# A change to a kernel

A Trainium2 kernel in raw Bass. Each change is traced through the code before it is run; then its result is given, and at the end why.

## The inputs

The reference program's inputs, by name, type and shape:

~~~text
x: float32 [32, 112, 256]
ctx_768: float32 [32, 375, 192]
L0_xattn_Wq: float32 [256, 1024]
L0_xattn_Wkv: float32 [192, 2048]
L0_xattn_Wproj: float32 [1024, 256]
L0_xattn_bproj: float32 [256]
L0_ffn_gate_w: float32 [256, 8]
L0_ffn_gate_up_w: float32 [8, 256, 1024]
L0_ffn_down_w: float32 [8, 512, 256]
~~~

## The kernel

This version passes the check below. Parts that the changes do not touch are left out, as marked.

~~~python
from contextlib import ExitStack
import numpy as np
import concourse.bass as bass
from concourse import mybir
from concourse.alu_op_type import AluOpType as ALU
F32 = mybir.dt.float32
F32R = mybir.dt.float32r
BF16 = mybir.dt.bfloat16
I32 = mybir.dt.int32
U32 = mybir.dt.uint32
ACT = mybir.ActivationFunctionType
AX = mybir.AxisListType
B, LQ, C = 32, 112, 256
LKV, CTX = 375, 192
H, DK = 16, 64
HD = H * DK
P = 128
NP = B // 2
KT, KR = 3, LKV // 3
LKE = LKV + 1
NJ = HD // P
HB = H // 2
HP = H // 2
HALF = HP // 2
NS = 4
# ... lines 26 to 28 left out
E, FF = 8, 512
TOK = B * LQ
CAP = TOK // P * P
assert CAP == TOK
STRIDE = CAP + P
NT = (2 * TOK + E * (P - 1)) // P
# ... lines 35 to 40 stand in the diff
    if odd:
        second = [("K", 2 * s + 1), ("q", s)] if s < 3 else [("q", s)]
    else:
        second = [("K", 2 * s + 1), ("q", HALF + s)] if s < 3 else [("xT", 0)]
# ... lines 45 to 47 left out
    return [(odd, s, part, kind, a) for part, items in enumerate((first, second, third)) for kind, a in items]
PAIR = [it for odd in (0, 1) for s in range(NS) for it in ahead(odd, s)]
assert len(PAIR) % 2 == 0 and [it[3] for it in PAIR[-2:]] == ["q", "V"]
# ... lines 51 to 53 left out
assert len(START) % 2 == 0
# ... lines 55 to 57 left out
class Ahead:
    def __init__(self, i):
        self.items = START if i is None else LAST if isinstance(i, int) and i == NP - 1 else PAIR
        k = 0 if i is None else i
        base = 0 if i is None else 1
        self.first = i is None
        self.n0 = base * len(START) + k * len(PAIR)
        self.split0 = base * n_split(START) + k * n_split(PAIR)
        self.v0 = base * (len(START) - n_split(START)) + k * (len(PAIR) - n_split(PAIR))
        self.bank0 = base * len(START) % 2
    def at(self, odd, step):
        return [[k for k, it in enumerate(self.items) if it[:3] == (odd, step, part)] for part in range(3)]
    def find(self, odd, kind, a):
        return [k for k, it in enumerate(self.items) if (it[0], it[3], it[4]) == (odd, kind, a)][0]
# ... lines 72 to 79 left out
    def split_in_pair_before(self, odd, kind, a):
        k = [n for n, it in enumerate(PAIR) if (it[0], it[3], it[4]) == (odd, kind, a)][0]
        return self.split0 - n_split(PAIR[k + 1:])
def known(v):
    return isinstance(v, int)
def there(v, end):
    return not known(v) or 0 <= v < end
def over_pairs(eng, body, first=1, end=NP - 1, tail=True):
    for i in range(first):
        body(i)
    with eng.Fori(first, end) as i:
        body(i)
    for i in range(end, NP):
        body(i)
# ... lines 94 to 101 stand in the diff
    return t[b] if known(b) else t[bass.ds(b, 1)].rearrange("o q c -> (o q) c")
def attention_and_experts(nc, x, ctx_in, Wq, Wkv, Wproj, bproj, gate_w, gate_up_w, down_w, out):
    tokens = out[0:TOK, :].rearrange("(b q) c -> b q c", q=LQ)
    bins = nc.dram_tensor("bins", [E * STRIDE + IDLE * P, W], F32).ap()
    with ExitStack() as stack:
        base = (nc.sbuf_base + 63) // 64 * 64
        size = (nc.sbuf_usable_end - base) // 64 * 64 - 64
        stack.enter_context(nc.sbuf_tensor("arena", [P, size // 4], F32))
        place = {"at": base + 64}
        def sb(name, shape, dt):
            bytes_ = int(np.prod(shape[1:])) * (2 if dt == BF16 else 4)
            t = nc.alloc_sbuf_tensor_at(name, shape, dt, offset=place["at"])
            place["at"] += (bytes_ + 31) // 32 * 32
            assert place["at"] <= base + size, name
            return t
        def sem(name):
            return stack.enter_context(nc.semaphore(name))
        ident = sb("ident", [P, P], F32)
        before = sb("before", [LQ, LQ], BF16)
        ones = sb("ones", [LQ, P], BF16)
        iota_e = sb("iota_e", [P, E], F32)
# ... lines 123 to 133 stand in the diff
        wgu_at = place["at"]
        raw = sb("raw", [P, 2, 2 * 2 * FF], F32)
        shared_from = place["at"]
        WqH = sb("WqH", [P, 2, HD], F32R)
        WqL = sb("WqL", [P, 2, HD], F32R)
        WkvH = sb("WkvH", [P, 2 * HD], F32R)
# ... lines 140 to 149 stand in the diff
        q_l = sb("q_l", [P, NJ, 2 * LQ], F32R)
        V = sb("V", [KR, KT, HD], F32)
# ... lines 152 to 158 stand in the diff
        bias = sb("bias", [LQ, C], F32)
        neg_max = sb("neg_max", [LQ, 4], F32)
        row_sum = sb("row_sum", [LQ, 2, HB], F32)
        inv_sum = sb("inv_sum", [LQ, HB], F32)
        inv_wide = sb("inv_wide", [LQ, HB * DK], F32)
        inv_rows = sb("inv_rows", [P, HALF * LQ], F32)
# ... lines 165 to 173 stand in the diff
        x_res = sb("x_res", [LQ, 2, C], F32)
# ... lines 175 to 181 stand in the diff
        minus_half = sb("minus_half", [LQ, 2], F32)
        hnT = sb("hnT", [P, 2, LQ], F32)
        neg_top = sb("neg_top", [LQ, 1], F32)
        gates = sb("gates", [LQ, E], F32)
# ... lines 186 to 189 left out
        chosen = sb("chosen", [LQ, E], BF16)
        bin_at = sb("bin_at", [LQ, E], F32)
        picked = sb("picked", [LQ, 2, E], F32)
        rank2 = sb("rank2", [LQ, 2], F32)
# ... lines 194 to 202 stand in the diff
        h_in = sb("h_in", [P, 4, W], F32)
        hT_h = sb("hT_h", [P, 2, 2, P], F32R)
        hT_l = sb("hT_l", [P, 2, 2, P], F32R)
        silu = sb("silu", [P, FF], F32)
        hid = sb("hid", [P, FF], F32)
        hidT = sb("hidT", [P, FJ, P], F32)
        y_out = sb("y_out", [P, 2, C], F32)
        assert place["at"] <= wd_at
        place["at"] = wd_at
        Wd = sb("Wd", [P, E, FJ, C], F32)
        place["at"] = scratch_at
# ... lines 214 to 218 left out
        t_te = sb("t_te", [P, NT, E], F32)
        t_tc = sb("t_tc", [P, NT, E], F32)
        e_of = sb("e_of", [P, NT], F32)
        prev = sb("prev", [P, NT], F32)
        within = sb("within", [P, NT], F32)
# ... lines 224 to 229 left out
        consts = sem("consts")
# ... lines 231 to 240 left out
        scores_made, max_done, exp_done = sem("scores_made"), sem("max_done"), sem("exp_done")
# ... lines 242 to 255 left out
        counts_made, binat_done, running_done = sem("counts_made"), sem("binat_done"), sem("running_done")
        picked_done, rank_done, row_done = sem("picked_done"), sem("rank_done"), sem("row_done")
        tsum_done, tinv_done = sem("tsum_done"), sem("tinv_done")
        hn_twin = sem("hn_twin")
# ... lines 260 to 279 stand in the diff
        @block.sync
        def _(sp):
            assert shared_from == wgu_at + 4 * 2 * 2 * 2 * FF
            def load_y(b, slot):
                cols = ctx_in[b:b + 1] if known(b) else ctx_in[bass.ds(b, 1)]
                cols = cols.rearrange("o c n -> (o c) n")
                sp.dma_start(y_sb[:, slot, 0, :], cols[0:P]).then_inc(y_in[slot], 16)
                sp.dma_start(y_sb[0:CT, slot, 1, :], cols[P:CTX]).then_inc(y_in[slot], 16)
                sp.dma_start(y_sb[CT:P, slot, 1, :], cols[P:CTX]).then_inc(y_in[slot], 16)
# ... lines 289 to 294 stand in the diff
            load_x(0)
            sp.dma_start(raw[0:CT, 1, :], Wkv[P:CTX, :]).then_inc(raw_in[1], 16)
            sp.dma_start(raw[CT:P, 1, :], Wkv[P:CTX, :]).then_inc(raw_in[1], 16)
            load_y(1, 1)
            sp.dma_start(gw[:], gate_w.rearrange("(k p) e -> p k e", p=P)).then_inc(small_in, 16)
            sp.dma_start(bias[:], bproj.rearrange("(o c) -> o c", o=1).to_broadcast([LQ, C])).then_inc(small_in, 16)
# ... lines 301 to 306 left out
            load_y(2, 0)
            sp.wait_ge(xn_done, 2)
            load_x(1)
            sp.wait_ge(y_lo, 2)
# ... lines 311 to 327 stand in the diff
                        if not known(b) or b >= 2:
                            sp.wait_ge(xb_done, b - 1)
                        sp.dma_start(x_res[:, odd, :], dram_at(x, b)).then_inc(xres_in[odd], 16)
                    if there(b - 1, B):
                        sp.wait_ge(x2_done, b)
                        sp.dma_start(dram_at(tokens, b - 1), x2[:, 1 - odd, :]).then_inc(x2_out[1 - odd], 16)
                    if not known(i) or i + 2 < NP:
# ... lines 335 to 337 left out
                    if odd and (not known(i) or i + 2 < NP):
                        sp.wait_ge(xn_done, 2 * (i + 2))
                        load_x(i + 2)
                    if known(i) and i == NP - 1 and odd:
                        sp.wait_ge(made, a.made(a.find(0, "q", 7)))
                        load_expert(sp, 1)
# ... lines 344 to 355 stand in the diff
            sp.wait_ge(x2_out[0], 16 * NP)
# ... lines 357 to 365 stand in the diff
                sp.dma_start(h_in[:, slot, :], bins[bass.ds(r, P), :]).then_inc(h_in_ld[slot], 16)
            for t in range(3):
                load_rows(t, t)
            def four_tiles(i):
                for k in range(4):
                    t = 4 * i + k
                    if there(t + 3, NT):
# ... lines 373 to 377 left out
            for k in range(2):
                sp.wait_ge(y_store[k], 16 * ((NT + 1 - k) // 2))
        @block.gpsimd
        def _(pool):
            pool.memset(pad_rows[:], 0.0).then_inc(consts, 1)
            pool.iota(dest[:], [[0, 2]], base=0, channel_multiplier=1,
                      allow_small_or_imprecise_dtypes=True).then_inc(consts, 1)
            pool.memset(ident[:], 0.0).then_inc(consts, 1)
            pool.memset(before[:], 1.0).then_inc(consts, 1)
            pool.memset(ones[:], 1.0).then_inc(consts, 1)
            pool.memset(le_mask[:], 1.0).then_inc(consts, 1)
            pool.memset(minus_half[:], -0.5).then_inc(consts, 1)
            pool.memset(running[:], 0.0).then_inc(consts, 1)
            pool.memset(tile_expert[:], 0).then_inc(consts, 1)
            for t in (yA_h, yA_l, yB):
                pool.memset(t[:, :, LKV:LKE].bitcast(F32), 0.0).then_inc(consts, 1)
            pool.iota(iota_e[:], [[1, E]], base=0, channel_multiplier=0,
                      allow_small_or_imprecise_dtypes=True).then_inc(consts, 1)
            pool.iota(iota_tile[:], [[P, CAP // P]], base=0, channel_multiplier=0,
# ... lines 397 to 408 stand in the diff
            pool.affine_select(out=le_mask[:], in_=le_mask[:], compare_op=ALU.is_ge, fill=0.0, base=0,
                               pattern=[[1, E], [-1, E]], channel_multiplier=0).then_inc(consts, 1)
            def norm_x(pair):
                pool.wait_ge(ag1, 2 * pair + 2)
                pool.sem_inc(passed, 1)
                pool.tensor_scalar(std1[:, :, 0], mv1[:, :, 1], EPS, None, ALU.add).then_inc(eps1, 1)
                pool.wait_ge(eps1, pair + 1)
                pool.tensor_tensor(std1[:, :, 1], std1[:, :, 0], minus_half[:, 0:2], ALU.pow).then_inc(rs1, 1)
                if not known(pair) or pair > 0:
                    a = Ahead(pair - 2 if not known(pair) or pair > 1 else None)
                    pool.wait_ge(made, a.made(a.find(int(a.first), "xT", 1)))
                pool.wait_ge(rs1, pair + 1)
                pool.sem_inc(passed, 1)
                for r in range(2):
                    pool.tensor_scalar(xn[:, r, :], x_sb[:, r, :], mv1[:, r, 0:1], std1[:, r, 1:2],
                                       ALU.subtract, ALU.mult).then_inc(xn_done, 1)
            norm_x(0)
            wp_hi, wp_lo = (t[:].rearrange("p k n -> p (k n)") for t in (WpH, WpL))
            pool.wait_ge(raw_in[1], 48)
# ... lines 428 to 444 stand in the diff
                pool.wait_ge(wgu_hi0, e + 1)
                lo_of_expert(e)
            def split_O(n, half, b):
# ... lines 448 to 455 left out
                pool.tensor_tensor(lo, O_now[:], hi.bitcast(F32), ALU.subtract).then_inc(OT_lo, 1)
            def split_y(b, slot, free):
# ... lines 458 to 463 left out
                pool.tensor_copy(yA_h[:, slot, 0:LKV], y_sb[:, slot, 0, :]).then_inc(y_hi, 1)
                pool.tensor_copy(yB[:, slot, 0:LKV], y_sb[:, slot, 1, :]).then_inc(y_hi, 1)
                pool.wait_ge(y_hi, 2 * b + 2)
                pool.tensor_tensor(yA_l[:, slot, 0:LKV], y_sb[:, slot, 0, :], yA_h[:, slot, 0:LKV].bitcast(F32),
                                   ALU.subtract).then_inc(y_lo, 1)
            split_y(1, 1, None)
            def pair(i):
                a = Ahead(i) if there(i, NP) else None
                for odd in (0, 1):
# ... lines 473 to 475 left out
                    if there(b, B):
# ... lines 477 to 481 left out
                        pool.tensor_tensor(x_bias[:, odd, :], x_res[:, odd, :], bias[:], ALU.add).then_inc(xb_done, 1)
                    if there(b - 1, B):
                        pool.wait_ge(ag2, b)
                        pool.sem_inc(passed, 1)
                        pool.tensor_scalar(std2[:, 0:1], mv2[:, 1:2], EPS, None, ALU.add).then_inc(eps2, 1)
# ... lines 487 to 490 left out
                        pool.wait_ge(rs2, b)
                        pool.sem_inc(passed, 1)
                        for k, signal in enumerate((hn_done, hn_twin)):
# ... lines 494 to 503 stand in the diff
                        split_y(b + 2, odd, (i + 2, a.made(a.find(odd, "V", (1, 2)))))
                    if not odd and (not known(i) or i + 1 < NP):
                        norm_x(i + 1)
                    if known(i) and i == NP - 1 and not odd:
                        split_expert(0)
# ... lines 509 to 518 stand in the diff
                for k in range(4):
                    t = 4 * i + k
                    if there(t - 1, NT):
                        pool.wait_ge(y_done, t)
# ... lines 523 to 526 left out
                        pool.indirect_dma_start(
                            out, bass.IndirectOffsetOnAxis(ap=dest_now[:, (k + 3) % 4:(k + 3) % 4 + 1], axis=0),
                            y_out[:, (k + 1) % 2, :], None, compute_op=ALU.add).then_inc(y_store[(k + 1) % 2], 16)
            over_tiles(pool, four_tiles)
        @block.scalar
        def _(act):
# ... lines 533 to 535 left out
            def evacuate(a, k):
                odd, step, part, kind, arg = a.items[k]
# ... lines 538 to 542 left out
                elif kind == "K":
                    nc.scalar.copy(K_h[:, arg, :], src[:, 0:LKE]).then_inc(hi_done, 1)
                elif kind == "q":
                    nc.scalar.copy(q_h[:, arg, :], src[:, 0:2 * LQ]).then_inc(hi_done, 1)
                else:
                    nc.scalar.copy(xT_h[:, :, arg * LQ:arg * LQ + LQ],
                                   src[:, 0:2 * LQ].rearrange("p (k q) -> p k q", k=2)).then_inc(hi_done, 1)
            def hi_of_experts(first, end):
                for e in range(first, end):
                    act.wait_ge(wgu_raw[e], 16)
                    nc.scalar.copy(Wgu[:, e, 0], Wgu[:, e, 1].bitcast(F32)).then_inc(wgu_hi, 1)
            a = Ahead(None)
            act.wait_ge(y_in[0], 48)
            nc.scalar.copy(yA_h[:, 0, 0:LKV], y_sb[:, 0, 0, :]).then_inc(y_hi, 1)
            nc.scalar.copy(yB[:, 0, 0:LKV], y_sb[:, 0, 1, :]).then_inc(y_hi, 1)
# ... lines 558 to 564 left out
            def weights_of(b, s, j):
                head = 4 * s + j
                act.wait_ge(max_done, H * b + head + 1)
                nc.scalar.activation(prob[:, j, :], S_ps[j][0:LQ, 0:LKV], ACT.Exp, bias=neg_max[:, j:j + 1],
                                     accum_out=row_sum[:, head // HB, head % HB:head % HB + 1]).then_inc(exp_done, 1)
            def turned(b, s, j):
                act.wait_ge(probT_made, H * b + 4 * s + j + 1)
# ... lines 572 to 577 left out
            def pair(i):
                a = Ahead(i) if there(i, NP) else None
                for odd in (0, 1):
                    b = 2 * i + odd
                    for s in range(NS):
                        first, second, third = a.at(odd, s) if a else ([], [], [])
# ... lines 584 to 586 left out
                        for k in first[:1]:
# ... lines 588 to 590 left out
                        for k in first[1:]:
# ... lines 592 to 600 left out
                        if there(b, B):
                            turned(b, s, 2)
                            turned(b, s, 3)
                        for k in third:
# ... lines 605 to 617 stand in the diff
            act.wait_ge(x2_out[0], 16 * NP)
            act.wait_ge(x2_out[1], 16 * NP + 16)
            act.wait_ge(scattered[0], 32 * NP)
            act.wait_ge(scattered[1], 32 * NP)
            def hi_of_rows(t, slot):
# ... lines 623 to 630 stand in the diff
                    if there(t, NT):
                        act.wait_ge(gate_made, t + 1)
                        if not known(t) or t >= 1:
                            act.wait_ge(hid_done, t)
# ... lines 635 to 640 stand in the diff
                            act.wait_ge(y_store[(k + 1) % 2], 16 * (2 * i + (k - 1) // 2))
                        act.wait_ge(dest_done, t)
                        nc.scalar.mul(y_out[:, (k + 1) % 2, :], down_ps[(k + 1) % 2][:, 0:C],
                                      share_now[:, (k + 3) % 4:(k + 3) % 4 + 1]).then_inc(y_done, 1)
            over_tiles(act, four_tiles)
        @block.vector
        def _(dve):
            def norm_x(pair):
                dve.wait_ge(x_in, 16 * (pair + 1))
                if not known(pair) or pair > 0:
                    dve.wait_ge(xn_done, 2 * pair)
                for r in range(2):
                    nc.vector.bn_stats(stat1[:, r, :], x_sb[:, r, :]).then_inc(st1, 1)
                for r in range(2):
                    dve.wait_ge(st1, 2 * pair + 1 + r)
                    dve.sem_inc(passed, 1)
                    nc.vector.bn_aggr(mv1[:, r, :], stat1[:, r, :]).then_inc(ag1, 1)
            def low_part(a, k):
                odd, step, part, kind, arg = a.items[k]
# ... lines 660 to 663 left out
                if kind == "K":
                    lo, ps, hi = K_l[:, arg, :], src[:, 0:LKE], K_h[:, arg, :]
                elif kind == "q":
                    lo, ps, hi = q_l[:, arg, :], src[:, 0:2 * LQ], q_h[:, arg, :]
                else:
                    lo, hi = xT_l[:, :, arg * LQ:arg * LQ + LQ], xT_h[:, :, arg * LQ:arg * LQ + LQ]
                    ps = src[:, 0:2 * LQ].rearrange("p (k q) -> p k q", k=2)
                nc.vector.tensor_tensor(lo, ps, hi.bitcast(F32), ALU.subtract).then_inc(lo_done, 1)
            def split_context(b, slot):
                dve.wait_ge(y_hi, 2 * b + 2)
                nc.vector.tensor_tensor(yB[CT:P, slot, 0:LKV], y_sb[CT:P, slot, 1, :], yB[CT:P, slot, 0:LKV].bitcast(F32),
                                        ALU.subtract).then_inc(yB_lo, 1)
            a = Ahead(None)
            dve.wait_ge(y_hi, 1)
            nc.vector.tensor_tensor(yA_l[:, 0, 0:LKV], y_sb[:, 0, 0, :], yA_h[:, 0, 0:LKV].bitcast(F32),
                                    ALU.subtract).then_inc(y_lo, 1)
# ... lines 680 to 682 left out
            nc.vector.tensor_tensor(WkvL[:], raw[:, 0, :], WkvH[:].bitcast(F32), ALU.subtract).then_inc(w_lo, 1)
            dve.wait_ge(w_hi, 2)
            nc.vector.tensor_tensor(WkvU[:], raw[:, 1, :], WkvT[:].bitcast(F32), ALU.subtract).then_inc(w_lo, 1)
# ... lines 686 to 688 left out
            nc.vector.scalar_tensor_tensor(WqL[:].rearrange("p k n -> p (k n)"), raw[:, 0, :], SCALE,
                                           WqH[:].rearrange("p k n -> p (k n)").bitcast(F32),
                                           ALU.mult, ALU.subtract).then_inc(w_lo, 1)
# ... lines 692 to 694 left out
            def invert_sums(n, half):
# ... lines 696 to 700 left out
                nc.vector.tensor_copy(inv_wide[:].rearrange("p (h d) -> p h d", h=HB),
                                      inv_sum[:].unsqueeze(2).to_broadcast([LQ, HB, DK])).then_inc(inv_done, 1)
# ... lines 703 to 708 left out
            def residual(i, b, slot):
# ... lines 710 to 713 left out
                nc.vector.tensor_tensor(x2[:, slot, :], C_ps[0:LQ, 0:C], x_bias[:, slot, :], ALU.add).then_inc(x2_done, 1)
                dve.wait_ge(x2_done, b + 1)
                nc.vector.bn_stats(stat2[:], x2[:, slot, :]).then_inc(st2, 1)
                dve.wait_ge(st2, b + 1)
                if not known(b) or b >= 1:
# ... lines 719 to 729 stand in the diff
                nc.vector.max(top[:], gates[:]).then_inc(top_done, 1)
                dve.wait_ge(top_done, b + 1)
                dve.sem_inc(passed, 1)
                nc.vector.max_index(top_i[:], top[:], gates[:]).then_inc(topi_done, 1)
            def mark(b, slot):
                dve.wait_ge(topi_done, b + 1)
                nc.vector.tensor_copy(top_f[:], top_i[:, 0:2]).then_inc(topf_done, 1)
                nc.vector.tensor_reduce(top_sum[:], top[:, 0:2], AX.X, ALU.add).then_inc(tsum_done, 1)
                dve.wait_ge(topf_done, b + 1)
                nc.vector.tensor_tensor(onehot[:], iota_e[0:LQ, :].unsqueeze(1).to_broadcast([LQ, 2, E]),
                                        top_f[:].unsqueeze(2).to_broadcast([LQ, 2, E]),
# ... lines 741 to 744 left out
                nc.vector.tensor_tensor(chosen[:], onehot[:, 0, :], onehot[:, 1, :], ALU.add).then_inc(chosen_done, 1)
                dve.wait_ge(tinv_done, b + 1)
                nc.vector.tensor_scalar(hn[:, slot, :, C + 1], top[:, 0:2], inv_top[:, 0:1], None, ALU.mult).then_inc(kept, 1)
                if not known(b) or b >= 1:
                    dve.wait_ge(next_dest, b)
                nc.vector.tensor_copy(hn[:, slot, :, C], dest[:]).then_inc(kept, 1)
                nc.vector.tensor_scalar(dest[:], dest[:], float(LQ), None, ALU.add).then_inc(next_dest, 1)
            def assign(b, slot):
                dve.wait_ge(counts_made, b + 1)
                nc.vector.tensor_tensor(bin_at[:], C_ps[0:LQ, 0:E], running[0:LQ, :], ALU.add).then_inc(binat_done, 1)
                dve.wait_ge(binat_done, b + 1)
                nc.vector.tensor_tensor(running[:], C_ps[:, E:2 * E], running[:], ALU.add).then_inc(running_done, 1)
                nc.vector.tensor_tensor(picked[:], onehot[:], bin_at[:].unsqueeze(1).to_broadcast([LQ, 2, E]),
                                        ALU.mult).then_inc(picked_done, 1)
                dve.wait_ge(picked_done, b + 1)
                nc.vector.tensor_reduce(rank2[:], picked[:], AX.X, ALU.add).then_inc(rank_done, 1)
                dve.wait_ge(rank_done, b + 1)
                nc.vector.scalar_tensor_tensor(bin_row[:, slot, :], top_f[:], float(STRIDE), rank2[:],
                                               ALU.mult, ALU.add).then_inc(row_done, 1)
            def most(b, s, j):
                dve.wait_ge(scores_made, H * b + 4 * s + j + 1)
                nc.vector.tensor_reduce(neg_max[:, j:j + 1], S_ps[j][0:LQ, 0:LKV],
                                        AX.X, ALU.max, negate=True).then_inc(max_done, 1)
            def turned(b, s, j):
                dve.wait_ge(probT_made, H * b + 4 * s + j + 1)
                nc.vector.tensor_copy(probT[:, j, :], S_ps[j][0:KR, 0:KT * LQ]).then_inc(probT_first, 1)
            def pair(i):
                a = Ahead(i) if there(i, NP) else None
                for odd in (0, 1):
                    b = 2 * i + odd
                    for s in range(NS):
                        first, second, third = a.at(odd, s) if a else ([], [], [])
# ... lines 777 to 792 left out
                        for k in first:
# ... lines 794 to 805 left out
                        if s == 2 and not odd and (not known(i) or i + 1 < NP):
                            norm_x(i + 1)
                        if s == 3 and there(b - 1, B):
                            choose(b - 1)
                        for k in third:
# ... lines 811 to 820 stand in the diff
                done[0] += 1
# ... lines 822 to 828 stand in the diff
            step(nc.vector.tensor_tensor(t_ee[:], n_tiles[:].unsqueeze(1).to_broadcast([P, E, E]), le_mask[:], ALU.mult))
            step(nc.vector.tensor_reduce(cum[:], t_ee[:], AX.X, ALU.add))
            step(nc.vector.tensor_tensor(cum_ex[:], cum[:], n_tiles[:], ALU.subtract))
            step(nc.vector.tensor_tensor(t_te[:], cum[:].unsqueeze(1).to_broadcast([P, NT, E]),
                                         iota_t[:].unsqueeze(2).to_broadcast([P, NT, E]), ALU.is_le))
            step(nc.vector.tensor_reduce(e_of[:], t_te[:], AX.X, ALU.add))
            step(nc.vector.tensor_tensor(t_tc[:], t_te[:], cum[:].unsqueeze(1).to_broadcast([P, NT, E]), ALU.mult))
            step(nc.vector.tensor_reduce(prev[:], t_tc[:], AX.X, ALU.max))
            step(nc.vector.tensor_tensor(within[:], iota_t[:], prev[:], ALU.subtract))
            step(nc.vector.tensor_scalar(within[:], within[:], float(P), None, ALU.mult))
# ... lines 839 to 845 stand in the diff
                                        hT_h[:, slot].rearrange("p k n -> p (k n)").bitcast(F32),
                                        ALU.subtract).then_inc(hT_lo, 1)
            def keep_dest(t, i, slot):
                if not known(t) or t >= 4:
                    dve.wait_ge(y_store[slot % 2], 16 * i)
                nc.vector.tensor_copy(dest_now[:, slot:slot + 1], h_in[:, slot, C:C + 1])
                nc.vector.tensor_copy(share_now[:, slot:slot + 1], h_in[:, slot, C + 1:C + 2]).then_inc(dest_done, 1)
            lo_of_rows(0, 0)
            keep_dest(0, 0, 0)
            def four_tiles(i):
                for k in range(4):
                    t = 4 * i + k
                    if there(t - 1, NT):
                        dve.wait_ge(hidT_made, t)
                        nc.vector.tensor_copy(hidT[:].rearrange("p j n -> p (j n)"), hidT_ps[:]).then_inc(hidT_done, 1)
                    if there(t + 1, NT):
                        lo_of_rows(t + 1, (k + 1) % 2)
                        keep_dest(t + 1, 2 * i + (k - 3) // 2 + 1, (k + 1) % 4)
                    if there(t, NT):
# ... lines 865 to 870 stand in the diff
            mm = nc.tensor.matmul
            def split_product(dst, pairs):
                todo = [(w, m) for wh, wl, mh, ml in pairs for w, m in ((wh, mh), (wh, ml), (wl, mh))]
                for n, (w, m) in enumerate(todo):
                    last = mm(dst, w, m, start=n == 0, stop=n == len(todo) - 1)
                return last
            def make(a, k, pair):
                odd, step, part, kind, arg = a.items[k]
                dst = A_ps[a.bank(k)]
                if not a.first or k >= 2:
# ... lines 881 to 885 left out
                    elif k == 1:
# ... lines 887 to 890 left out
                if kind == "xT":
                    pe.wait_ge(xn_done, 2 * (0 if a.first else pair + 1) + arg + 1)
                    for t in range(2):
                        last = nc.tensor.transpose(dst[:, t * LQ:t * LQ + LQ], xn[:, arg, t * P:t * P + P],
                                                   ident[0:LQ, 0:LQ])
                elif kind == "K":
                    if arg == 0:
                        pe.wait_ge(y_lo, 1 if a.first else 2 * pair + odd + 2)
                        pe.wait_ge(yB_lo, 1 if a.first else 2 * pair + odd + 2)
                    c = slice(arg * P, arg * P + P)
                    last = product_ctx(dst[:, 0:LKE], c, slot, slice(0, LKE), True)
                elif kind == "q":
                    if arg == 0:
                        pe.wait_ge(lo_done, a.split(a.find(1 if a.first else 0, "xT", 1)))
                        if a.first:
                            pe.wait_ge(w_lo, 3)
                    c = slice(arg * P, arg * P + P)
                    last = split_product(dst[:, 0:2 * LQ], [(WqH[:, t, c], WqL[:, t, c], xT_h[:, t, :], xT_l[:, t, :])
# ... lines 909 to 916 left out
            def product_ctx(dst, c, slot, rows, weights_stay):
                todo = [(WkvH[:, c], yA_h[:, slot, rows]), (WkvH[:, c], yA_l[:, slot, rows]),
                        (WkvL[:, c], yA_h[:, slot, rows]), (WkvT[:, c], yB[:, slot, rows]),
                        (WkvU[:, c], yB[:, slot, rows])]
                for n, (w, y) in enumerate(todo):
# ... lines 922 to 924 left out
            pe.wait_ge(consts, N_CONSTS)
# ... lines 926 to 930 left out
            def scores(a, odd, s):
                if odd:
                    pe.wait_ge(lo_done, a.split(a.find(0, "K", 2 * s + 1)))
                elif s < 2:
# ... lines 935 to 939 left out
                for k in range(2):
                    p = 2 * s + k
                    for n, (w, m) in enumerate(todo):
                        for r in range(2):
                            rows = slice(r * DK, r * DK + DK)
                            last = mm(S_ps[2 * k + r][0:LQ, 0:LKE], w[rows, p, q], m[rows, p, :],
                                      start=n == 0, stop=n == len(todo) - 1)
                            if n == len(todo) - 1:
                                last.then_inc(scores_made, 1)
            def turn_prob(b, s, k):
                for j in (2 * k, 2 * k + 1):
                    pe.wait_ge(exp_done, H * b + 4 * s + j + 1)
# ... lines 952 to 955 left out
            def weigh(a, odd, s, b):
# ... lines 957 to 963 left out
                for k in range(2):
                    p = 2 * s + k
                    pe.wait_ge(probT_second if k else probT_first, 2 * NS * b + 2 * s + 2)
# ... lines 967 to 979 left out
            def project(b):
# ... lines 981 to 984 left out
                split_product(C_ps[0:LQ, 0:C], [(OT_h[:, j, :], OT_l[:, j, :], WpH[:, j, :], WpL[:, j, :])
# ... lines 986 to 1011 left out
            def pair(i):
                a = Ahead(i) if there(i, NP) else None
                for odd in (0, 1):
                    b = 2 * i + odd
                    for s in range(NS):
                        first, second, third = a.at(odd, s) if a else ([], [], [])
                        if there(b, B):
                            scores(a, odd, s)
                        for k in first[:1]:
# ... lines 1021 to 1025 left out
                        for k in first[1:]:
# ... lines 1027 to 1051 left out
            over_pairs(pe, pair)
            pe.wait_ge(plan, N_PLAN)
# ... lines 1054 to 1059 left out
            def experts_from(i, first, n):
                c = 4 * i + first + 1
                return nc.values_load_multi_w_load_instructions(
                    tile_expert[0:1, c:c + n] if known(i) else tile_expert[0:1, bass.ds(c, n)],
                    engines=(mybir.EngineType.PE,), min_val=0, max_val=E - 1)[1]
            def hidden(dst, e, slot, half):
                c = slice(half * FF, half * FF + FF)
                return split_product(dst, [(hT_h[:, slot, j, :], hT_l[:, slot, j, :], Wgu[:, e, 0, j, c], Wgu[:, e, 1, j, c])
# ... lines 1068 to 1079 stand in the diff
                for k in range(4):
                    t = 4 * i + k
                    if k == 1:
                        experts += experts_from(i, 3, 2)
                    if there(t - 1, NT):
# ... lines 1085 to 1087 left out
                        for j in range(FJ):
                            last = nc.tensor.transpose(hidT_ps[:, j * P:j * P + P], hid[:, j * P:j * P + P], ident[:])
                        last.then_inc(hidT_made, 1)
                    if there(t + 1, NT):
                        turn_rows(i if k < 3 else i + 1, t + 1, (k + 1) % 4)
                    if there(t, NT):
# ... lines 1094 to 1096 left out
                    if there(t - 1, NT):
                        pe.wait_ge(hidT_done, t)
                        if known(t) and t == 1:
                            pe.wait_ge(wd_early, 16)
                            pe.wait_ge(wd_in, 16)
                        if not known(t) or t >= 3:
                            pe.wait_ge(y_done, t - 2)
                        for j in range(FJ):
                            last = mm(down_ps[(k + 1) % 2][:, 0:C], hidT[:, j, :], Wd[:, experts[k], j, :],
                                      start=j == 0, stop=j == FJ - 1)
                        last.then_inc(down_made, 1)
                    if there(t + 1, NT):
# ... lines 1109 to 1112 left out
def kernel(**inputs):
# ... lines 1114 to 1121 left out
    out = nc.dram_tensor("out", (TOK + P, C), F32, kind="ExternalOutput").ap()
    attention_and_experts(nc, *args, out)
    r = run_bass_kernel_spmd(nc, [arrays], core_ids=[0])
    return r.results[0]["out"][0:TOK].reshape(B, LQ, C)
~~~

## The check

Each version is built for the chip and then run in the instruction-level simulator with its race detector on. The run must end, and the outputs must be finite and agree with the reference within bounds. A version can fail by a data race, a semaphore race, a deadlock, NaN or inf, wrong values, a read of memory that it has not written, or a refusal by the build. The simulator fills memory that was never written with NaN and refuses most reads of bytes that still belong to an earlier tile.

## Change 1, to the kernel above

~~~diff
--- before.py
+++ after.py
@@ -35,6 +35,7 @@
 assert NT % 4 == 3
 IDLE = NT - 2 * TOK // P
 FJ = FF // P
+OPEN = 2
 W = C + 2
 def ahead(odd, s):
     first = [("K", 2 * s), ("V", ((0, 2), (1, 0), (1, 2))[s]) if s < 3 else ("K", 7)]
@@ -94,8 +95,9 @@
     if tail:
         body(NP)
 def over_tiles(eng, body):
-    body(0)
-    with eng.Fori(1, NT // 4) as i:
+    for i in range(OPEN):
+        body(i)
+    with eng.Fori(OPEN, NT // 4) as i:
         body(i)
     body(NT // 4)
 def dram_at(t, b):
@@ -123,11 +125,9 @@
         le_mask = sb("le_mask", [P, E, E], F32)
         iota_tile = sb("iota_tile", [P, CAP // P], F32)
         iota_t = sb("iota_t", [P, NT], F32)
-        iota_p = sb("iota_p", [P, E], F32)
         running = sb("running", [P, E], F32)
         tile_row = sb("tile_row", [P, NT], I32)
         tile_expert = sb("tile_expert", [P, NT + 5], I32)
-        pad_row = sb("pad_row", [P, E], I32)
         dest = sb("dest", [LQ, 2], F32)
         dest_now = sb("dest_now", [P, 4], I32)
         share_now = sb("share_now", [P, 4], F32)
@@ -140,10 +140,6 @@
         WkvL = sb("WkvL", [P, 2 * HD], F32R)
         WkvT = sb("WkvT", [P, 2 * HD], F32R)
         WkvU = sb("WkvU", [P, 2 * HD], F32R)
-        y_sb = sb("y_sb", [P, 2, 2, LKV], F32)
-        yA_h = sb("yA_h", [P, 2, LKE], F32R)
-        yA_l = sb("yA_l", [P, 2, LKE], F32R)
-        yB = sb("yB", [P, 2, LKE], F32R)
         K_h = sb("K_h", [P, NJ, LKE], F32R)
         K_l = sb("K_l", [P, NJ, LKE], F32R)
         q_h = sb("q_h", [P, NJ, 2 * LQ], F32R)
@@ -152,7 +148,9 @@
         prob = sb("prob", [LQ, 4, LKV], F32)
         probT = sb("probT", [KR, 4, KT * LQ], F32)
         x_sb = sb("x_sb", [LQ, 2, C], F32)
-        assert place["at"] >= shared_from + (E - 1) * 2 * 2 * 2 * FF * 4
+        expert_bytes = 2 * 2 * 2 * FF * 4
+        assert place["at"] <= shared_from + (E - 1) * expert_bytes
+        place["at"] = shared_from + (E - 1) * expert_bytes
         WpH = sb("WpH", [P, NJ, C], F32R)
         WpL = sb("WpL", [P, NJ, C], F32R)
         gw = sb("gw", [P, 2, E], F32)
@@ -165,9 +163,6 @@
         O_now = sb("O_now", [P, HALF * LQ], F32)
         OT_h = sb("OT_h", [P, NJ, LQ], F32R)
         OT_l = sb("OT_l", [P, NJ, LQ], F32R)
-        xn = sb("xn", [LQ, 2, C], F32)
-        xT_h = sb("xT_h", [P, 2, 2 * LQ], F32R)
-        xT_l = sb("xT_l", [P, 2, 2 * LQ], F32R)
         stat1 = sb("stat1", [LQ, 2, 6], F32)
         mv1 = sb("mv1", [LQ, 2, 2], F32)
         std1 = sb("std1", [LQ, 2, 2], F32)
@@ -175,7 +170,7 @@
         x_bias = sb("x_bias", [LQ, 2, C], F32)
         x2 = sb("x2", [LQ, 2, C], F32)
         hn = sb("hn", [LQ, 2, 2, W], F32)
-        pad_rows = sb("pad_rows", [P, E, W], F32)
+        pad_rows = sb("pad_rows", [P, W], F32)
         stat2 = sb("stat2", [LQ, 6], F32)
         mv2 = sb("mv2", [LQ, 2], F32)
         std2 = sb("std2", [LQ, 2], F32)
@@ -194,9 +189,17 @@
         bin_row = sb("bin_row", [LQ, 2, 2], I32)
         top_sum = sb("top_sum", [LQ, 1], F32)
         inv_top = sb("inv_top", [LQ, 1], F32)
-        part1_end = place["at"]
         wd_at = base + size - E * FJ * C * 4
-        early = -(-(part1_end - wd_at) // (FJ * C * 4))
+        assert place["at"] <= wd_at
+        early = 2
+        place["at"] = wd_at + early * FJ * C * 4
+        y_sb = sb("y_sb", [P, 2, 2, LKV], F32)
+        yA_h = sb("yA_h", [P, 2, LKE], F32R)
+        yA_l = sb("yA_l", [P, 2, LKE], F32R)
+        yB = sb("yB", [P, 2, LKE], F32R)
+        xn = sb("xn", [LQ, 2, C], F32)
+        xT_h = sb("xT_h", [P, 2, 2 * LQ], F32R)
+        xT_l = sb("xT_l", [P, 2, 2 * LQ], F32R)
         place["at"] = wgu_at
         Wgu = sb("Wgu", [P, E, 2, 2, 2 * FF], F32R)
         scratch_at = place["at"]
@@ -260,20 +263,19 @@
         kept, next_dest = sem("kept"), sem("next_dest")
         scattered = [sem("scattered0"), sem("scattered1")]
         pads_ready = sem("pads_ready")
-        idle_out, pads_out, pads_late = sem("idle_out"), sem("pads_out"), sem("pads_late")
+        idle_out, prefilled = sem("idle_out"), [sem("prefilled0"), sem("prefilled1")]
         plan = sem("plan")
         wd_early, wd_in = sem("wd_early"), sem("wd_in")
         wgu_raw = [sem(f"wgu_raw{e}") for e in range(E)]
-        wgu_hi, wgu_hi0 = sem("wgu_hi"), sem("wgu_hi0")
-        wgu_lo = [sem("wgu_lo_pool"), sem("wgu_lo_dve")]
+        wgu_hi, wgu_hi0, wgu_ready = sem("wgu_hi"), sem("wgu_hi0"), sem("wgu_ready")
         dest_done = sem("dest_done")
         h_in_ld = [sem(f"h_in{k}") for k in range(4)]
         hT_made, hT_hi, hT_lo = sem("hT_made"), sem("hT_hi"), sem("hT_lo")
         gate_made, up_made, silu_done, hid_done = sem("gate_made"), sem("up_made"), sem("silu_done"), sem("hid_done")
         hidT_made, hidT_done, down_made, y_done = sem("hidT_made"), sem("hidT_done"), sem("down_made"), sem("y_done")
         y_store = [sem("y_store0"), sem("y_store1")]
-        N_CONSTS = 19
-        N_PLAN = 14
+        N_CONSTS = 18
+        N_PLAN = 13
         block = stack.enter_context(nc.Block())
         def load_expert(eng, e):
             eng.dma_start(Wgu[:, e, 1].bitcast(F32), gate_up_w[e].rearrange("(k p) n -> p k n", p=P)).then_inc(wgu_raw[e], 16)
@@ -289,6 +291,11 @@
             def load_x(pair):
                 rows = x[bass.ds(2 * pair, 2)] if not known(pair) else x[2 * pair:2 * pair + 2]
                 sp.dma_start(x_sb[:], rows.rearrange("b q c -> q b c")).then_inc(x_in, 16)
+            blocks = bins[0:E * STRIDE, :].rearrange("(e n p) w -> n p e w", e=E, p=P)
+            def prefill(k, slot):
+                rows = blocks[k:k + 1] if known(k) else blocks[bass.ds(k, 1)]
+                sp.dma_start(rows.rearrange("o p e w -> (o p) e w"),
+                             pad_rows[:].unsqueeze(1).to_broadcast([P, E, W])).then_inc(prefilled[slot], 16)
             sp.sem_inc(x2_out[1], 16)
             load_y(0, 0)
             sp.dma_start(raw[:, 0, :], Wkv[0:P, :]).then_inc(raw_in[0], 16)
@@ -311,17 +318,18 @@
             sp.wait_ge(yB_lo, 2)
             load_y(3, 1)
             sp.wait_ge(pads_ready, 1)
-            for k in range(IDLE):
-                r = E * STRIDE + k * P
-                sp.dma_start(bins[r:r + P, :], pad_rows[:, k, :]).then_inc(idle_out, 16)
+            sp.dma_start(bins[E * STRIDE:E * STRIDE + IDLE * P, :].rearrange("(n p) w -> p n w", p=P),
+                         pad_rows[:].unsqueeze(1).to_broadcast([P, IDLE, W])).then_inc(idle_out, 16)
+            for k in range(2):
+                prefill(k, k)
             def pair(i):
                 a = Ahead(i)
                 if known(i) and i == NP - 2:
                     sp.wait_ge(w_lo, 3)
                     sp.wait_ge(wp_done, 2)
                     load_expert(sp, 0)
-                    sp.dma_start(Wd[:, early:E].rearrange("p e k n -> p (e k) n"),
-                                 down_w[early:E].rearrange("e (k p) n -> p (e k) n", p=P)).then_inc(wd_early, 16)
+                    sp.dma_start(Wd[:, 0:early].rearrange("p e k n -> p (e k) n"),
+                                 down_w[0:early].rearrange("e (k p) n -> p (e k) n", p=P)).then_inc(wd_early, 16)
                 for odd in (0, 1):
                     b = 2 * i + odd
                     if there(b, B):
@@ -344,12 +352,12 @@
                         sp.wait_ge(made, a.n0 + len(a.items))
                         for e in (2, 3):
                             load_expert(sp, e)
-            over_pairs(sp, pair, 1, NP - 2)
-            sp.wait_ge(plan, 1)
-            pad_starts = nc.values_load_multi_w_load_instructions(
-                pad_row[0:1, E // 2:E], engines=(mybir.EngineType.SP,), min_val=0, max_val=E * STRIDE - P)[1]
-            for e, start in zip(range(E // 2, E), pad_starts):
-                sp.dma_start(bins[bass.ds(start, P), :], pad_rows[:, e, :]).then_inc(pads_late, 16)
+                        sp.dma_start(Wd[:, early:E].rearrange("p e k n -> p (e k) n"),
+                                     down_w[early:E].rearrange("e (k p) n -> p (e k) n", p=P)).then_inc(wd_in, 16)
+                    if there(b + 2, STRIDE // P):
+                        sp.wait_ge(prefilled[odd], 16 * (i + 1))
+                        prefill(b + 2, odd)
+            over_pairs(sp, pair, 1, NP - 3)
             sp.wait_ge(plan, N_PLAN)
             sp.wait_ge(counts_made, B)
             sp.wait_ge(gates_done, B)
@@ -357,9 +365,7 @@
             sp.wait_ge(x2_out[1], 16 * NP + 16)
             sp.wait_ge(scattered[0], 32 * NP)
             sp.wait_ge(scattered[1], 32 * NP)
-            sp.wait_ge(pads_out, 16 * (E // 2))
-            sp.wait_ge(pads_late, 16 * (E // 2))
-            sp.wait_ge(idle_out, 16 * IDLE)
+            sp.wait_ge(idle_out, 16)
             def load_rows(t, slot):
                 r = sp.value_load(tile_row[0:1, t:t + 1] if known(t) else tile_row[0:1, bass.ds(t, 1)],
                                   min_val=0, max_val=E * STRIDE + (IDLE - 1) * P)
@@ -397,12 +403,10 @@
                       allow_small_or_imprecise_dtypes=True).then_inc(consts, 1)
             pool.iota(iota_t[:], [[1, NT]], base=0, channel_multiplier=0,
                       allow_small_or_imprecise_dtypes=True).then_inc(consts, 1)
-            pool.iota(iota_p[:], [[STRIDE, E]], base=0, channel_multiplier=1,
-                      allow_small_or_imprecise_dtypes=True).then_inc(consts, 1)
             pool.wait_ge(consts, N_CONSTS - 3)
             pool.affine_select(out=ident[:], in_=ident[:], compare_op=ALU.not_equal, fill=1.0, base=0,
                                pattern=[[-1, P]], channel_multiplier=1).then_inc(consts, 1)
-            pool.iota(pad_rows[:, :, C:C + 1], [[0, E], [1, 1]], base=TOK, channel_multiplier=1,
+            pool.iota(pad_rows[:, C:C + 1], [[1, 1]], base=TOK, channel_multiplier=1,
                       allow_small_or_imprecise_dtypes=True).then_inc(pads_ready, 1)
             pool.affine_select(out=before[:], in_=before[:], compare_op=ALU.is_gt, fill=0.0, base=0,
                                pattern=[[1, LQ]], channel_multiplier=-1).then_inc(consts, 1)
@@ -428,17 +432,21 @@
             pool.tensor_copy(wp_hi, raw[:, 1, :]).then_inc(wp_done, 1)
             pool.wait_ge(wp_done, 1)
             pool.tensor_tensor(wp_lo, raw[:, 1, :], wp_hi.bitcast(F32), ALU.subtract).then_inc(wp_done, 1)
-            def scatter(b, slot):
+            def scatter(b, slot, blocks_before):
                 pool.wait_ge(row_done, b + 1)
                 pool.wait_ge(hn_twin, b + 1)
                 pool.wait_ge(kept, 2 * b + 2)
+                even, odd = ((b + 2) // 2, (b + 1) // 2) if known(b) else blocks_before
+                pool.wait_ge(prefilled[0], 16 * (min(even, 15) if known(b) else even))
+                if not known(b) or b >= 1:
+                    pool.wait_ge(prefilled[1], 16 * (min(odd, 14) if known(b) else odd))
                 pool.sem_inc(passed, 1)
                 for k in range(2):
                     pool.indirect_dma_start(bins, bass.IndirectOffsetOnAxis(ap=bin_row[:, slot, k:k + 1], axis=0),
                                             hn[:, slot, k, :], None).then_inc(scattered[slot], 16)
             def lo_of_expert(e):
                 pool.tensor_tensor(Wgu[:, e, 1], Wgu[:, e, 1].bitcast(F32), Wgu[:, e, 0].bitcast(F32),
-                                   ALU.subtract).then_inc(wgu_lo[0], 1)
+                                   ALU.subtract).then_inc(wgu_ready, 1)
             def split_expert(e):
                 pool.wait_ge(wgu_raw[e], 16)
                 pool.tensor_copy(Wgu[:, e, 0], Wgu[:, e, 1].bitcast(F32)).then_inc(wgu_hi0, 1)
@@ -494,10 +502,7 @@
                             pool.tensor_scalar(hn[:, 1 - odd, k, 0:C], x2[:, 1 - odd, :], mv2[:, 0:1], std2[:, 1:2],
                                                ALU.subtract, ALU.mult).then_inc(signal, 1)
                     if there(b - 2, B):
-                        scatter(b - 2, odd)
-                    if known(i) and i == NP and not odd:
-                        pool.wait_ge(wgu_hi, 4)
-                        lo_of_expert(5)
+                        scatter(b - 2, odd, (i, i - 1 + odd))
                     if there(b, B):
                         split_O(2 * b, 0, b)
                     if there(b, B) and (not known(i) or i + 1 < NP):
@@ -509,10 +514,6 @@
                     if known(i) and i == NP - 1 and odd:
                         split_expert(1)
             over_pairs(pool, pair, 2)
-            pool.wait_ge(plan, 1)
-            for e in range(E // 2):
-                pool.indirect_dma_start(bins, bass.IndirectOffsetOnAxis(ap=pad_row[:, e:e + 1], axis=0),
-                                        pad_rows[:, e, :], None).then_inc(pads_out, 16)
             for slot in range(2):
                 pool.wait_ge(x2_out[slot], 16 * NP + 16 * slot)
             def four_tiles(i):
@@ -605,13 +606,15 @@
                             evacuate(a, k)
                         if s % 2 and there(b, B):
                             copy_inverses(2 * b + s // 2)
+                        if known(i) and i == NP - 1 and odd and s == NS - 1:
+                            act.wait_ge(scores_made, B * H)
+                            for e in (4, 5):
+                                load_expert(act, e)
                         if known(i) and i == NP and not odd and s == 0:
                             act.wait_ge(pv_made, B * NS)
-                            for e in range(4, E):
+                            for e in (6, 7):
                                 load_expert(act, e)
-                            hi_of_experts(2, 6)
-                        if known(i) and i == NP and not odd and s == 3:
-                            hi_of_experts(6, E)
+                            hi_of_experts(2, 4)
             over_pairs(act, pair)
             act.wait_ge(plan, N_PLAN)
             act.wait_ge(counts_made, B)
@@ -623,8 +626,6 @@
                 act.wait_ge(hT_made, t + 1)
                 nc.scalar.copy(hT_h[:, slot].rearrange("p k n -> p (k n)"), hT_ps[:, 0:2 * P]).then_inc(hT_hi, 1)
             hi_of_rows(0, 0)
-            act.dma_start(Wd[:, 0:early].rearrange("p e k n -> p (e k) n"),
-                          down_w[0:early].rearrange("e (k p) n -> p (e k) n", p=P)).then_inc(wd_in, 16)
             def four_tiles(i):
                 for k in range(4):
                     t = 4 * i + k
@@ -635,6 +636,8 @@
                         nc.scalar.activation(silu[:], gate_ps[k % 2][:], ACT.Silu).then_inc(silu_done, 1)
                     if there(t + 1, NT):
                         hi_of_rows(t + 1, (k + 1) % 2)
+                    if known(t) and t + 4 < E:
+                        hi_of_experts(t + 4, t + 5)
                     if there(t - 1, NT):
                         act.wait_ge(down_made, t)
                         if not known(t) or t >= 3:
@@ -719,11 +722,12 @@
                     dve.wait_ge(hn_twin, b)
                 dve.sem_inc(passed, 1)
                 nc.vector.bn_aggr(mv2[:], stat2[:]).then_inc(ag2, 1)
-            def lo_of_experts(first, end):
-                for e in range(first, end):
-                    dve.wait_ge(wgu_hi, e - 1)
-                    nc.vector.tensor_tensor(Wgu[:, e, 1], Wgu[:, e, 1].bitcast(F32), Wgu[:, e, 0].bitcast(F32),
-                                            ALU.subtract).then_inc(wgu_lo[1], 1)
+            def lo_of_expert(e):
+                dve.wait_ge(wgu_hi, e - 1)
+                if e == 2:
+                    dve.wait_ge(wgu_ready, 2)
+                nc.vector.tensor_tensor(Wgu[:, e, 1], Wgu[:, e, 1].bitcast(F32), Wgu[:, e, 0].bitcast(F32),
+                                        ALU.subtract).then_inc(wgu_ready, 1)
             def choose(b):
                 dve.wait_ge(gates_done, b + 1)
                 dve.sem_inc(passed, 1)
@@ -811,10 +815,6 @@
                             low_part(a, k)
                         if s == 3 and there(b, B) and (not known(i) or i + 1 < NP):
                             split_context(b + 2, odd)
-                        if known(i) and i == NP and not odd and s == 1:
-                            lo_of_experts(2, 4)
-                        if known(i) and i == NP and not odd and s == 3:
-                            lo_of_experts(4, 5)
             over_pairs(dve, pair)
             done = [0]
             def step(ins):
@@ -822,7 +822,6 @@
                 ins.then_inc(plan, 1)
                 dve.wait_ge(plan, done[0])
             dve.wait_ge(running_done, B)
-            step(nc.vector.tensor_tensor(pad_row[:], iota_p[:], running[:], ALU.add))
             step(nc.vector.tensor_tensor(t_cmp[:], running[:].unsqueeze(2).to_broadcast([P, E, CAP // P]),
                                          iota_tile[:].unsqueeze(1).to_broadcast([P, E, CAP // P]), ALU.is_gt))
             step(nc.vector.tensor_reduce(n_tiles[:], t_cmp[:], AX.X, ALU.add))
@@ -839,7 +838,6 @@
             step(nc.vector.scalar_tensor_tensor(tile_row[:], e_of[:], float(STRIDE), within[:], ALU.mult, ALU.add))
             step(nc.vector.tensor_scalar(tile_expert[:, 1:NT + 1], e_of[:], float(E - 1), None, ALU.min))
             assert done[0] == N_PLAN
-            lo_of_experts(6, E)
             def lo_of_rows(t, slot):
                 dve.wait_ge(hT_hi, t + 1)
                 nc.vector.tensor_tensor(hT_l[:, slot].rearrange("p k n -> p (k n)"), hT_ps[:, 0:2 * P],
@@ -865,6 +863,8 @@
                         dve.wait_ge(silu_done, t + 1)
                         dve.wait_ge(up_made, t + 1)
                         nc.vector.tensor_tensor(hid[:], up_ps[k % 2][:], silu[:], ALU.mult).then_inc(hid_done, 1)
+                    if known(t) and t + 2 < E:
+                        lo_of_expert(t + 2)
             over_tiles(dve, four_tiles)
         @block.tensor
         def _(pe):
@@ -1068,12 +1068,14 @@
                                            for j in range(2)])
             def gate(t, e, slot):
                 pe.wait_ge(hT_lo, t + 1)
+                if known(t) and t < 4 * OPEN:
+                    pe.wait_ge(wgu_ready, e + 1)
+                elif known(t) and t == 4 * OPEN:
+                    pe.wait_ge(wgu_ready, E)
                 if not known(t) or t >= 2:
                     pe.wait_ge(silu_done, t - 1)
                 hidden(gate_ps[slot][:], e, slot, 0).then_inc(gate_made, 1)
             turn_rows(0, 0, 0)
-            for k, lo_parts in enumerate((3, E - 3)):
-                pe.wait_ge(wgu_lo[k], lo_parts)
             gate(0, experts_from(0, 0, 1)[0], 0)
             def four_tiles(i):
                 experts = experts_from(i, -1, 4)
~~~

### Trace

Step 1. Hunks in order.
- `OPEN = 2`: `over_tiles` unrolls i = 0 and 1.
- `iota_p` and `pad_row` go; y_sb, yA_h, yA_l, yB, xn and xT_h/l move into the Wd range; WpH is pinned at `shared_from + (E - 1) * expert_bytes`; `pad_rows` becomes [P, W]; `early = 2`.
- Semaphores: `prefilled[2]` and `wgu_ready` replace pads_out, pads_late and wgu_lo; N_CONSTS 18, N_PLAN 13.
- SP: `prefill` writes 128-row blocks of every expert; the idle rows become one DMA; Wd[0:2] loads at NP-2, Wd[2:8] at NP-1 odd; the loop end is NP-3.
- Pool: scatter waits on `prefilled`; the pad scatters and `lo_of_expert(5)` go.
- ACT: experts 4, 5 load after `scores_made`, 6, 7 after `pv_made`; hi copies of 4..7 move into tiles 0..3.
- DVE: lo parts of 2..7 move into tiles 0..5. PE: gate waits on `wgu_ready`.

Step 2. Counts. Pool's const increments: nine memsets and iotas up to tile_expert, three y tails, iota_e, iota_tile, iota_t give 15 = N_CONSTS - 3; three affine_selects give 18. The printed plan steps are eleven through the scaling of `within`, plus tile_row and tile_expert, which gives 13. Both agree.

Step 3. Shared space. Expert bytes are 16384, seven of them 114688. WqH/L 16384, four Wkv 32768, K 24064, q 14336, V 12288, prob 6016, probT 5376, x_sb 2048 sum to 113280, so the new `<=` holds. In the Wd range, 24576 bytes follow the two early experts; y_sb 6016, three y splits 9024, xn 2048, xT 3584 make 20672. They fit.

Step 4. Does part 1 stay under wd_at? Constants come to about 2336 bytes, Wgu 131072, WpH onward about 43360 (16384 Wp, 1088 gw and bias, 3968 small and inverse rows, 1792 O_now, 7168 OT, 6144 x buffers, 4128 hn, 1056 pad_rows, about 1630 of small ones, some of them unprinted). With Wd 32768 this is about 209536. The Trainium skill's SBUF page gives about 208 KiB usable, 212992, so some 3300 bytes remain less the base. The exact base and the end are not printed; the sum leans to fitting.

Step 5. What does each expert load overwrite? Offsets from shared_from: e4 is 49152..65536 (K_h, K_l), e5 65536..81920 (K_l, q_h, q_l). `act.wait_ge(scores_made, B * H)` needs 512; each step gives four, 16 per batch, 32 batches. PE issues the b = 31, s = 3 scores at the start of that step, so the wait is reachable, and K and q have no later reader. e6 reaches q_l and V, e7 V, prob, probT and x_sb; these wait `pv_made` at B * NS. x_sb's last reader, norm_x(15), feeds xn, transposes and scores, hence pv_made. Ordered.

Step 6. Wd[2:8] over y and x splits: it follows `sp.wait_ge(made, a.n0 + len(a.items))` in the last pair. Every K and V product read yA and yB, which required y_lo and yB_lo, which followed the reads of y_sb; xT and xn were read by counted products. Later splits are barred by `i + 1 < NP`. Closed. Wd[0:2] lies above all part-1 storage, by `assert place["at"] <= wd_at`.

Step 7. Scratch now starts at WpH. The t_ buffers total under 8192 bytes, inside WpH; h_in through y_out take 4128 + 12288 = 16416, over WpH, WpL and 32 bytes of gw. DVE begins after `running_done` B, which depends on project(31), its residual, its gates and its counts, so WpH and gw reads are over. h_in and hT writers wait N_PLAN. No open reader remains.

Step 8. Prefill counts. STRIDE / P = 3712 / 128 = 29 blocks. Blocks 0 and 1 go first; batch b issues b + 2. In the loop i = 1..12 the largest is 27; known i = 13 even gives 28, odd gives 29 and is refused. So even blocks number 15 and odd 14. At i = 0 SP waits 16, at i = 1 it waits 32: one DMA in flight per semaphore, so partial increments of two DMAs cannot mix.

Step 9. Could a scatter meet a later prefill? Batch b's ranks stay below 112(b+1), thus in blocks 0..b. Known b = 0 waits even 1; b = 1 waits 1 and 1. In the loop b' = 2i - 2 + odd waits even i and odd i - 1 + odd; at i = 14 odd that is 14 and 14, both reachable. b' = 28 waits 15 and 14, and the minimum caps the rest. Block 2i - 1 is issued by SP in pair i - 2, whose printed waits need nothing of Pool's pair i. No cycle appears.

Step 10. Final reads of bins: SP no longer waits for the last prefill, yet Pool's waits for 240 and 224 precede its last scatters, and SP waits `scattered` 32 * NP for both slots. `idle_out` is 16 for one DMA. All rows are written.

Step 11. Is `wgu_ready` a semaphore race? Pool raises it to 2; DVE at e = 2 waits for 2 before its own six in-order increments. So value e + 1 means experts 0..e are ready, and 8 is reached at t = 5.

Step 12. Can PE starve? DVE's lo(t+2) follows hid(t), and its `wgu_hi` count e - 1 matches ACT: 2, 3 in the last pair, then t + 4 during tiles 0..3. PE's gate(t+1) needs an expert at most about t + 2. A skew leaving early experts empty would block it; with 7168 choices over 8 experts, tiles 0..5 belong to expert 0 or a neighbour. gate(8) is known, from i = 1, and waits 8; later gates inherit it.

Step 13. `pe.wait_ge(wgu_ready, e + 1)` takes a loaded register value. Loop waits already use register expressions, and e was loaded on PE. PE's dynamic Wgu reads overlap in time with DVE's writes to other experts: disjoint bytes once addresses are resolved.

Step 14. No fault was met. The riskiest access is PE's expert read while later experts are still being split, closed by `pe.wait_ge(wgu_ready, e + 1)` with DVE's `dve.wait_ge(wgu_ready, 2)`. Residual doubt is the space margin and the treatment of dynamic addresses. The forecast is a pass.

Verdict before the run: it passes the check (chance of passing: 77 in 100).

### Result

The version passed the check.

## Why change 1 passed

A near version deadlocked:

~~~text
DeadlockException: Deadlock detected!
simulate(): machine quiescent with 20 timeline(s) still parked — deadlock:
  core 0 I-1112: parked on SemWait { wait: SyncWait { sync_type: semaphore, id: 205, ant_name: Some("y_done"), wait_mode: sem_ge_imm, wait_value: Some(1), wait_reg: None }, receive_overhead_ns: 8 }
  core 0 I-1997: parked on SemWait { wait: SyncWait { sync_type: semaphore, id: 195, ant_name: Some("hT_made"), wait_mode: sem_ge_imm, wait_value: Some(1), wait_reg: None }, receive_overhead_ns: 8 }
[cut]
~~~

From that version to this one:

~~~diff
--- before.py
+++ after.py
@@ -366,5 +366,5 @@
             sp.wait_ge(scattered[0], 32 * NP)
             sp.wait_ge(scattered[1], 32 * NP)
-            sp.wait_ge(idle_out, 16 * IDLE)
+            sp.wait_ge(idle_out, 16)
             def load_rows(t, slot):
                 r = sp.value_load(tile_row[0:1, t:t + 1] if known(t) else tile_row[0:1, bass.ds(t, 1)],
~~~

The version holds because the completion count of the idle rows matches the wait on it. NT = (7168 + 1016) // 128 = 63, and 2 * TOK // P = 56, so IDLE = 7. The rows now go out in one transfer, which broadcasts `pad_rows[:].unsqueeze(1).to_broadcast([P, IDLE, W])` and ends with `.then_inc(idle_out, 16)`. No other printed line raises `idle_out`, so `sp.wait_ge(idle_out, 16)` is met exactly.

The near version kept `sp.wait_ge(idle_out, 16 * IDLE)`. That asks for 112 where only 16 ever comes. SP stops before the first `load_rows`, so no tile reaches `h_in`.

The message names no engine. Likely I-1997, waiting for `hT_made` at 1, is `act.wait_ge(hT_made, t + 1)` at t = 0. Likely I-1112, waiting for `y_done` at 1, is `pool.wait_ge(y_done, t)` at t = 1. Both lie downstream of the missing rows.

The deciding rule comes from the code: a wait may ask for no more than its semaphore's increments add up to. The Trainium skill's DMA page agrees that a DMA's full increment of 16 means all its data has landed. On a chip the near version would be expected to hang as well (not run).

The trace in hindsight. The forecast was right. Step 10 decided it: "`idle_out` is 16 for one DMA" is the line on which the near version deadlocked, though IDLE = 7 and the old 112 were never worked out. Step 14 ranked the `wgu_ready` reads as riskiest; no run shown tests that.

Two statements are false, though neither changes the forecast. Step 6 says that Wd[0:2] lies above all part-1 storage, but y_sb through xT_l are placed above it, from `place["at"] = wd_at + early * FJ * C * 4`; it lies between the two groups and still overlaps neither. Step 12 puts the hi copies of experts 2 and 3 in the last pair, but `hi_of_experts(2, 4)` stands under `i == NP`, the tail pass after it. The recount gives 18 constants, 13 plan steps, 113280 shared bytes, 20672 relocated bytes, 29 blocks, and prefill totals of 240 and 224.

Step 4 rested on unprinted buffers and on an unprinted base and end; the pass shows that the layout fits. Step 12 guessed at expert skew, and step 13 at register-valued waits; the pass settles both in the simulator for these inputs only.

To carry over. When a change merges several DMAs into one, add up the increments that remain on their semaphore and compare the sum with every wait on it, including a wait far below on the issuing queue.
